# A change to a kernel

A Trainium2 kernel in raw Bass. Each change is traced through the code before it is run; then its result is given, and at the end why.

## The inputs

From the reference program:

~~~python
kernel_name = 'mk_decoder_postln_d2_seqx_r8_8a0f2f'
~~~

The reference program's inputs, by name, type and shape:

~~~text
x: float32 [16, 64, 256]
ctx_2048: float32 [16, 64, 256]
mask_BxS2_ik0: int32 [16, 64]
L0_attn_Wq: float32 [256, 256]
L0_attn_Wk: float32 [64, 256]
L0_attn_Wv: float32 [64, 256]
L0_attn_memory: float32 [64, 64]
L0_attn_memory_norm: float32 [64, 1]
L0_attn_memory_weight: float32 [1]
L0_xattn_Wq: float32 [64, 64]
L0_xattn_bq: float32 [64]
L0_xattn_Wk: float32 [64, 64]
L0_xattn_bk: float32 [64]
L0_xattn_Wv: float32 [64, 64]
L0_xattn_bv: float32 [64]
L0_xattn_Wo: float32 [64, 64]
L0_xattn_bo: float32 [64]
L0_ffn_rw1: float32 [256, 128]
L0_ffn_rw2: float32 [128, 8]
L0_ffn_w1: float32 [8, 256, 1024]
L0_ffn_b1: float32 [8, 1024]
L0_ffn_w2: float32 [8, 1024, 256]
L0_ffn_b2: float32 [8, 256]
L1_attn_Wq: float32 [256, 256]
L1_attn_Wk: float32 [256, 256]
L1_attn_Wv: float32 [256, 256]
L1_attn_Wo: float32 [256, 256]
L1_attn_Wb: float32 [256, 16]
L1_xattn_Wq: float32 [256, 256]
L1_xattn_bq: float32 [256]
L1_xattn_Wk: float32 [256, 256]
L1_xattn_bk: float32 [256]
L1_xattn_Wv: float32 [256, 256]
L1_xattn_bv: float32 [256]
L1_xattn_Wo: float32 [256, 256]
L1_xattn_bo: float32 [256]
L1_xattn_ln_gamma: float32 [256]
L1_xattn_ln_beta: float32 [256]
L1_xattn_residual_scale: float32 []
L1_ffn_gate_weight: float32 [64, 256]
L1_ffn_inv_mapping: int32 [8, 8]
L1_ffn_mask_up_W: float32 [8, 256, 8]
L1_ffn_gate_W: float32 [8, 176, 256]
L1_ffn_gate_qa: float32 [8, 8, 8, 256]
L1_ffn_gate_qb: float32 [8, 8, 176, 8]
L1_ffn_gate_scale: float32 [8, 176]
L1_ffn_up_W: float32 [8, 176, 256]
L1_ffn_up_qa: float32 [8, 8, 8, 256]
L1_ffn_up_qb: float32 [8, 8, 176, 8]
L1_ffn_up_scale: float32 [8, 176]
L1_ffn_down_W: float32 [8, 256, 176]
L1_ffn_down_qa: float32 [8, 8, 8, 176]
L1_ffn_down_qb: float32 [8, 8, 256, 8]
L1_ffn_down_scale: float32 [8, 256]
L1_ffn_sh_gate_W: float32 [352, 256]
L1_ffn_sh_up_W: float32 [352, 256]
L1_ffn_sh_down_W: float32 [256, 352]
~~~

## The kernel

This version passes the check below. Parts that the changes do not touch are left out, as marked.

~~~python
from contextlib import ExitStack
import numpy as np
import concourse.bass as bass
from concourse import mybir
F32 = mybir.dt.float32
F16 = mybir.dt.float16
BF16 = mybir.dt.bfloat16
I32 = mybir.dt.int32
ALU = mybir.AluOpType
ACT = mybir.ActivationFunctionType
AX = mybir.AxisListType
P = 128
B, S, D = 16, 64, 256
NT = B * S // P
KC = D // P
# ... lines 16 to 20 left out
HX, DHX = 8, 8
# ... lines 22 to 24 left out
H1, DH1 = 16, 16
CH, CHUNKS = 16, 4
E1, FX, KX, RX, I1, TOP1 = 64, 8, 8, 8, 176, 6
TAIL = I1 - P
# ... lines 29 to 31 left out
PACKS = {
# ... lines 33 to 37 left out
               ("before", P, (P,)), ("full_tiles", P, (NT,)), ("tile_no", P, (ROW_TILES,))],
# ... lines 39 to 55 left out
    return sum(int(np.prod(shape)) for _, _, shape in parts)
def views(ap, parts):
    out, at = {}, 0
    for name, rows, shape in parts:
# ... lines 60 to 67 left out
    def __init__(self, sem, base=0, before=None):
        self.sem, self.n, self.base, self.before = sem, base, base, before
    def by(self, instruction):
        instruction.then_inc(self.sem, 1)
        self.n += 1
        return self.n
class Arena:
    def __init__(self, tensor, size):
        self.t, self.size, self.at = tensor, size, 0
    def take(self, *shape, dtype=F32):
        n = int(np.prod(shape))
        words = n if dtype in (F32, I32, mybir.dt.uint32) else (n + 1) // 2
        words += words % 2
        assert self.at + words <= self.size, (self.at, words)
        v = self.t[:, self.at:self.at + words]
        if dtype != F32:
            v = v.bitcast(dtype)
        v = v[:, 0:n]
        self.at += words
        if len(shape) == 2:
            v = v.rearrange("p (a b) -> p a b", b=shape[1])
        elif len(shape) == 3:
            v = v.rearrange("p (a b c) -> p a b c", b=shape[1], c=shape[2])
        elif len(shape) == 4:
            v = v.rearrange("p (a b c d) -> p a b c d", b=shape[1], c=shape[2], d=shape[3])
        return v
def wide(ap, axis, n):
    v = ap.unsqueeze(axis)
    shape = list(v.shape)
    shape[axis] = n
    return v.to_broadcast(shape)
def build(nc, a):
    ctx = ExitStack()
    with ctx:
# ... lines 102 to 104 left out
        def again(name, old, total):
            renamed.append((name, Signal(old.sem, total, old)))
            return renamed[-1][1]
        ARENA, BEYOND = 48000, 5200
        arena = Arena(ctx.enter_context(nc.sbuf_tensor("arena", [P, ARENA + BEYOND], F32)), ARENA)
        psum = ctx.enter_context(nc.psum_tensor("psum", [P, 8 * BANK], F32))
        def bank(i, n=1):
            return psum[:, i * BANK:(i + n) * BANK]
# ... lines 113 to 117 left out
        ctok = arena.take(NT, D)
        mean_var = arena.take(NT, 2)
        stats = arena.take(NT, 6)
# ... lines 121 to 126 left out
        dve_step, act_step, pool_step = signal("dve_step"), signal("act_step"), signal("pool_step")
        xt_ps, xt_sb = signal("xt_ps"), signal("xt_sb")
        x_norm, ln_var, ln_std = signal("x_norm"), signal("ln_var"), signal("ln_std")
        out_done = signal("out_done")
        less_mean = signal("less_mean")
        arena.at = keep
# ... lines 133 to 138 left out
        AM = 4
        am = arena.take(AM, D)
# ... lines 141 to 151 left out
        arena.at = both_at
# ... lines 153 to 163 left out
        s0_ps, s0_ready, t0_ps, pt0_ready, o0_ps, ov0_sb, ot0_ps, o0_read, xa_ready = (
            signal(n) for n in ("s0_ps", "s0_ready", "t0_ps", "pt0_ready", "o0_ps", "ov0_sb", "ot0_ps",
                                "o0_read", "xa_ready"))
        arena.at = keep
# ... lines 168 to 184 left out
        pj_ps, qr_ready, rep_ps, hi_ready, st_ready = (
            signal(n) for n in ("pj_ps", "qr_ready", "rep_ps", "hi_ready", "st_ready"))
        x0_ready = signal("x0_ready")
        vx_ps, vx_sb, selm_ready = signal("vx_ps"), signal("vx_sb"), signal("selm_ready")
# ... lines 189 to 195 left out
        arena.at = keep
# ... lines 197 to 235 left out
        arena.at = w2_at
# ... lines 237 to 239 left out
        arena.at = w1_at
        w1_tile = arena.take(2, KC, I0)
        assert mid0_at <= w1_at
        back = w1_tile.rearrange("p r k i -> p (r k i)").rearrange("p (n d) -> p n d", d=D)
        at = columns(PACKS["consts"][:[n for n, _, _ in PACKS["consts"]].index("angles")])
# ... lines 245 to 251 left out
        lanes_ready = signal("lanes_ready")
        r1_ps, r1_sb, lg_ps, p_exp, p_sub = (
            signal(n) for n in ("r1_ps", "r1_sb", "lg_ps", "p_exp", "p_sub"))
        marks_ready, cnt_ps, wc_ready, wct_ps, wct_sb = (
            signal(n) for n in ("marks_ready", "cnt_ps", "wc_ready", "wct_ps", "wct_sb"))
        b1_gelu, ce_ps, b1_spread, ceb_sb, const_read = (
# ... lines 258 to 275 left out
        arena.at = w_a1_at
        w_a1 = arena.take(columns(PACKS["w_attn1"]))
        a1 = views(w_a1, PACKS["w_attn1"])
        arena.at = keep
        first1_at = arena.at
        qk1 = arena.take(NT, 2 * D)
        kp1 = arena.take(2, KC, B * S)
        arena.at = first1_at
        ti1, nd1 = arena.take(2, CH, CHUNKS * CH), arena.take(CH, CHUNKS * CH)
        arena.at = first1_at
# ... lines 286 to 293 left out
        vz1 = arena.t[:, ARENA:ARENA + NT * (D + H1)].rearrange("p (j c) -> p j c", c=D + H1)
        assert NT * (D + H1) <= BEYOND - KC * B * S
# ... lines 296 to 306 left out
        sq1 = kw1 = na1[:, CHUNKS - 1, B * KC - 4:, :].rearrange("p u x -> p (u x)").rearrange("p (a d) -> p a d", a=2)
        end1_at = arena.at
        arena.at = na1_at
# ... lines 310 to 314 left out
        arena.at = end1_at
        rk1 = arena.take(NT, H1)
        std1 = arena.take(NT, H1)
        beta1 = arena.take(NT, H1)
        mx1 = arena.take(2, 8)
        rs1 = arena.take(2, H1)
# ... lines 321 to 327 stand in the diff
        POOL_FROM = 6
        spread1 = std1.rearrange("p j h -> p (j h)")
        (pj1_ps, pj1_sb, ss_part, ss_ready, ss_std, bz_exp, turned1, tr1_ps, ft_sb, kb1_ready, a1_ps,
         sm_ready, sm_exp, pt_ps, pt_sb, vb1_ps, vb1_sb, o1_ps, on1_ready, ot1_ps,
         ot1_sb, y1_ps, y1_read, blank1) = (signal(n) for n in (
# ... lines 333 to 338 stand in the diff
        causal_ready = again("causal_ready", selm_ready, 2)
        g1_ps = again("g1_ps", ontx_ps, B)
# ... lines 341 to 347 left out
        mx_ready = again("mx_ready", lanes_ready, 2)
        sm_pool = again("sm_pool", marks_ready, 2)
# ... lines 350 to 359 left out
        arena.at = mid0_at
# ... lines 361 to 364 left out
        arena.at = w2_at - columns(PACKS["w_route0"]) - 2 - B * P
        assert low0_at <= arena.at
        v_kept = arena.take(B, P)
        arena.at = w_a1_at - KC * B * S
# ... lines 369 to 389 left out
        arena.at = keep
        q5 = arena.take(KC, B * S)
        assert arena.at <= ft1_at
        arena.at = ft1_at
        w_x1 = arena.take(columns(PACKS["w_xattn1"]))
        x1 = views(w_x1, PACKS["w_xattn1"])
        kb5 = arena.take(B, KC, 2, S)
        assert arena.at <= xv1_at
        arena.at = xv1_at
        vb5 = arena.take(B, 8, 34)
        s5, pt5 = arena.take(2, 2, 2 * D), arena.take(2, 2 * D)
        mask5 = arena.take(B, dtype=I32)
        attend5, off5 = arena.take(B), arena.take(B)
        FIRST5 = 5
        on5, ot5 = arena.take(2, D), arena.take(2, KC, P)
        rs5 = arena.take(2, H1)
# ... lines 406 to 411 stand in the diff
             "mask_in", "k5_in", "v5_in", "k5_out", "v5_out", "vb5_ready", "kq5_ps", "kq5_sb", "v5_ps", "v5_sb", "blank5", "kb5_ready", "b5_ps",
             "s5_ready", "pt5_ready", "o5_ps", "on5_ready", "ot5_ps", "ot5_sb", "y5_ps", "y5_read", "x_beta"))
        w_f1_at = ARENA - columns(PACKS["w_ffn1"]) - 2 * columns(EXPERT)
        assert end5 <= w_f1_at
        arena.at = w_f1_at
        k5, v5 = arena.take(KC, B * S), arena.take(B, P)
        assert arena.at <= end1_at
        arena.at = w_f1_at
# ... lines 420 to 422 left out
        arena.at = keep
# ... lines 424 to 427 left out
        map_i, map_f = arena.take(FX * KX, dtype=I32), arena.take(FX * KX)
# ... lines 429 to 458 left out
        p6_sub = again("p6_sub", qr_ready, 2 * NT)
        wd6_ready = again("wd6_ready", st_ready, 2 * B)
        sel6_ready = again("sel6_ready", vx_sb, NT + 1)
# ... lines 462 to 468 left out
        scaled6 = signal("scaled6")
        tail_blank = signal("tail_blank")
# ... lines 471 to 477 stand in the diff
        sh_silu = again("sh_silu", otx_sb, B)
        mid_act = again("mid_act", elu_exp, 1)
# ... lines 480 to 497 left out
        def bank_free(pe, key):
            if ring[key] >= 4:
                before = order[ring[key] - 4]
                if before in by_dve:
# ... lines 502 to 511 stand in the diff
        @block.sync
        def _(sp):
# ... lines 514 to 517 left out
            late = columns(PACKS["consts"][:[n for n, _, _ in PACKS["consts"]].index("selmax")])
            sp.dma_start(w_x0, a["w_xattn0"]).then_inc(loaded["w_xattn0"].sem, 16)
            sp.dma_start(ctok, a["ctx"].rearrange("(j p) d -> p j d", p=P)).then_inc(loaded["ctx"].sem, 16)
# ... lines 521 to 524 left out
            sp.wait_ge(x_norm.sem, NT)
# ... lines 526 to 528 left out
            sp.wait_ge(x_norm.sem, 2 * NT)
            sp.dma_start(a["rows"].rearrange("(j p) d -> p j d", p=P), x).then_inc(rows_out.sem, 16)
# ... lines 531 to 559 left out
            sp.dma_start(a["kept"][0], k_kept.rearrange("p k n -> p (k n)")).then_inc(k5_out.sem, 16)
            sp.wait_ge(v5_sb.sem, 4)
            sp.dma_start(a["kept"][1], v_kept.rearrange("p b x -> p (b x)")).then_inc(v5_out.sem, 16)
            sp.wait_ge(xv1_blank.sem, xv1_blank.base + 1)
            sp.wait_ge(pj1_sb.sem, NT)
# ... lines 565 to 569 left out
            for part, (first, end) in enumerate(((0, CH), (CH, KC * B - 4))):
                sp.wait_ge(na_act.sem, na_act.base + end // 2)
                sp.wait_ge(na_dve.sem, na_dve.base + end // 2)
                for chunk in range(1, CHUNKS):
                    rows = slice(32 * chunk, 32 * chunk + CH)
                    sp.dma_start(na1[rows, 0, first:end, :], na1[rows, chunk, first:end, :]).then_inc(gather_dma.sem, 16)
# ... lines 576 to 591 left out
            sp.wait_ge(x_norm.sem, 4 * NT)
# ... lines 593 to 604 left out
            for f in range(FX):
                if f == 2:
                    sp.wait_ge(x_norm.sem, 5 * NT)
# ... lines 608 to 624 left out
            sp.wait_ge(x_norm.sem, NT * 5 + 2)
# ... lines 626 to 630 left out
        def _(pool):
            def do(instruction, s=pool_step):
                pool.wait_ge(s.sem, s.by(instruction))
# ... lines 634 to 657 left out
            pool.wait_ge(x_norm.sem, NT)
# ... lines 659 to 661 left out
            pool.wait_ge(x_norm.sem, 2 * NT)
            do(pool.memset(b1_cols, 0.0))
            pool.wait_ge(b1_gelu.sem, 1)
# ... lines 665 to 694 left out
            pool.wait_ge(x_norm.sem, 3 * NT)
            pool.wait_ge(k5_out.sem, 16)
            pool.wait_ge(v5_out.sem, 16)
            for keys in kbt1:
# ... lines 699 to 704 stand in the diff
            do(pool.memset(ti1.rearrange("p g j x -> p (g j x)"), 0.0))
            do(pool.memset(spread1, 0.0))
# ... lines 707 to 716 left out
            for group in GROUP_ORDER:
                units = slice(UNITS * group, UNITS * group + UNITS)
# ... lines 719 to 721 left out
            for chunk in (2, 3):
                rows = slice(32 * chunk, 32 * chunk + 32)
                do(pool.tensor_copy(na1[rows, chunk, :, :].rearrange("p u (h i) -> p (u h) i", i=CH),
                                    wide(c["ident"][rows, 32 * chunk:32 * chunk + CH], 1, B * KC * 8)), unit_pool)
            for n in range(POOL_FROM, 2 * NT):
# ... lines 727 to 729 left out
                do(pool.tensor_tensor(out=sm, in0=raw1(W_ORDER[n]).rearrange("p (h t) -> p h t", t=S),
                                      in1=wide(mx1[:, n % 2, :], 2, S), op=ALU.subtract), sm_pool)
# ... lines 732 to 745 left out
            for i in range(4):
# ... lines 747 to 750 left out
                for r in range(2):
                    rows = slice(64 * r, 64 * r + 64)
                    do(pool.tensor_tensor(
                        out=vb5[rows, 4 * i:4 * i + 4, :, 17 * r:17 * r + DH1],
                        in0=v5[rows, 4 * i:4 * i + 4, :].rearrange("p b (q c) -> p b q c", c=DH1),
                        in1=wide(x1["bv"][rows, :].rearrange("p (q r c) -> p q r c", r=2, c=DH1)[:, :, r, :], 1, 4),
                        op=ALU.add), vb5_ready)
            for j in range(NT):
                pool.wait_ge(xt_ps.sem, 2 * NT + j + 1)
                x_beta.by(pool.tensor_tensor(out=x[:, j, :], in0=x[:, j, :], in1=x1["beta"], op=ALU.add))
            pool.wait_ge(x_norm.sem, 5 * NT)
            do(pool.memset(wm6.rearrange("p a n -> p (a n)"), 0.0))
            do(pool.memset(ha6.rearrange("p a n -> p (a n)"), 0.0), tail_blank)
            for n in range(STEPS):
# ... lines 765 to 767 left out
                cols = slice(half * BANK, (half + 1) * BANK)
                for i, (kind, rows) in enumerate((("g", slice(0, P)), ("silu", slice(64, 64 + TAIL)))):
# ... lines 770 to 773 left out
        def _(pe):
            ident = c["ident"]
            def keep_clock(count, spare, eye=ident):
                for _ in range(count):
                    pe.matmul(bank(spare), eye, wide(eye, 1, BANK // P), start=True, stop=True)
            def turn_x(use, tiles=range(NT)):
                for j in tiles:
                    t = (use - 1) * NT + j
                    pe.wait_ge(x_norm.sem, NT * (XT_AFTER[use] - 1) + j + 1)
                    if t >= 2:
                        pe.wait_ge(xt_sb.sem, t - 1)
# ... lines 785 to 790 stand in the diff
                pe.wait_ge(loaded[("x", "x_late")[n]].sem, 16)
                if u >= 2:
# ... lines 793 to 809 left out
            def project(u):
# ... lines 811 to 815 left out
                if side == "q":
                    pe.wait_ge(x_norm.sem, j + 1)
                if u >= 2:
                    pe.wait_ge(qr_ready.sem, u - 1)
                src = ctok if side == "k" else x
                pj_ps.by(pe.matmul(bank(u % 2)[:, 0:D], x0["w" + side], src[:, j, :], start=True, stop=True))
# ... lines 822 to 830 stand in the diff
                            rows = slice(64 * p, 64 * p + 64)
                            last = pe.matmul(replicated(u, p)[:, g * D:(g + 1) * D], w[rows, g, :], qr[rows, u % 2, i, :],
# ... lines 833 to 835 left out
            def output_bias_x():
                pe.wait_ge(qr_ready.sem, NT)
                for h in range(2):
                    last = pe.matmul(bank(0)[S * h:S * h + S, 0:1], x0["wo"][0:S, :], x0["bv"][0:S, :], start=True, stop=True)
                vx_ps.by(last)
            def values_in_x(j):
# ... lines 842 to 848 stand in the diff
                pe.wait_ge(kb_ready.sem, b // 2 + 1)
                if b >= 2:
                    pe.wait_ge(s0_ready.sem, b - 1)
                for pair in range(2):
                    for r in range(2):
                        for e in range(2):
                            rows = slice(64 * e + 32 * r, 64 * e + 32 * r + 32)
# ... lines 856 to 860 left out
            def memory0(j):
                if j >= 4 and j % 2 == 0:
                    pe.wait_ge(mem_read.sem, j - 2)
                for pair in range(2):
                    for e in range(2):
                        rows = slice(64 * e, 64 * e + 64)
# ... lines 867 to 871 left out
            def turn_scores0(b):
                pe.wait_ge(s0_ready.sem, b + 1)
# ... lines 874 to 902 left out
            for u in range(NT + 1):
# ... lines 904 to 908 left out
                    replicate(u - 1)
                if 4 <= u < 6:
# ... lines 911 to 917 stand in the diff
            scores0(0)
            pe.wait_ge(v_sb.sem, 4)
# ... lines 920 to 929 stand in the diff
                memory0(j)
            pe.wait_ge(mem_read.sem, 6)
            scores0(1)
            pe.wait_ge(vx_sb.sem, NT + 1)
# ... lines 934 to 967 left out
            def less_max(b, h, n):
                r0, _, _ = head_rows(h)
# ... lines 970 to 1026 left out
            pe.wait_ge(st_ready.sem, 4 * NT)
# ... lines 1028 to 1133 left out
            pe.wait_ge(marks_ready.sem, 1)
            pe.matmul(bank(6)[:, 0:E0 * (NT + 1)], c["before"], both[:, :, 1:NT + 2], start=True, stop=False)
            pe.wait_ge(marks_ready.sem, 2)
# ... lines 1137 to 1144 left out
            for half in range(2):
                pe.wait_ge(lanes_ready.sem, half + 1)
# ... lines 1147 to 1153 left out
            pe.wait_ge(wc_ready.sem, 1)
# ... lines 1155 to 1175 left out
            def project5(u):
# ... lines 1177 to 1181 left out
                w, src = (kv1["wk"], ct5) if u < 4 else (x1["wq"], xt)
                for k in range(KC):
                    last = pe.matmul(bank(kq_bank(u)), w[:, k, m * P:(m + 1) * P],
                                     src[:, k, n * BANK:(n + 1) * BANK], start=(k == 0), stop=(k == KC - 1))
                kq5_ps.by(last)
            def project_v5(i):
                if i >= 2:
                    pe.wait_ge(v5_sb.sem, i - 1)
                for b in range(4 * i, 4 * i + 4):
                    for r in range(2):
                        for k in range(KC):
                            last = pe.matmul(bank(4 + i % 2)[64 * r:64 * r + 64, (b % 4) * P:(b % 4 + 1) * P],
                                             ct5[:, k, b * S:(b + 1) * S],
                                             kv1["wv"][:, k, :].rearrange("p (q r c) -> p q r c", r=2, c=DH1)[:, :, r, :],
# ... lines 1196 to 1206 left out
            for j in range(NT):
# ... lines 1208 to 1210 left out
                if j == 2:
                    turn_x(2, range(4, NT))
# ... lines 1213 to 1218 stand in the diff
                for k in range(KC):
                    last = pe.matmul(bank(3 + 2 * (j % 2))[:, 0:D + H1], xt[:, k, j * P:(j + 1) * P], a1["wvb"][:, k, :],
                                     start=(k == 0), stop=(k == KC - 1))
                pj1_ps.by(last)
            def turn_heads1(j):
# ... lines 1224 to 1226 left out
                for half, parts in enumerate(((qk1[:, j, 0:D], kw1[:, j % 2, :]), (qk1[:, j, D:2 * D],))):
                    if j >= 1:
                        pe.wait_ge(ft_sb.sem, 2 * (j - 1) + half + 1)
                    for n, src in enumerate(parts):
                        for k in range(KC):
                            last = pe.transpose(bank(6 + half)[:, (2 * n + k) * P:(2 * n + k + 1) * P],
                                                src[:, k * P:(k + 1) * P], ident)
# ... lines 1234 to 1400 left out
            def scores5(j):
                pe.wait_ge(kb5_ready.sem, 2 * j + 2)
                if j >= 2:
                    pe.wait_ge(s5_ready.sem, 2 * (j - 1))
                for i in range(2):
                    b = 2 * j + i
                    for k in range(KC):
                        for r in range(2):
                            for quad in range(4):
                                g, e = divmod(quad, 2)
                                rows, at = slice(32 * quad, 32 * quad + 32), ((i * KC + k) * 2 + r) * S
# ... lines 1412 to 1425 left out
            def turn_out5(j):
# ... lines 1427 to 1429 left out
                for k in range(KC):
                    last = pe.transpose(bank(0)[:, k * P:(k + 1) * P], on5[:, j % 2, k * P:(k + 1) * P], ident)
# ... lines 1432 to 1442 stand in the diff
                if j < NT:
                    values1(j)
# ... lines 1445 to 1600 left out
        def _(act):
            def do(instruction, s=act_step):
                act.wait_ge(s.sem, s.by(instruction))
            def copy_xt(use, tiles=range(NT)):
                for j in tiles:
                    t = (use - 1) * NT + j
                    act.wait_ge(xt_ps.sem, t + 1)
                    xt_sb.by(act.activation(xt[:, :, j * P:(j + 1) * P],
                                            bank(t % 2)[:, 0:D].rearrange("p (k n) -> p k n", k=KC), ACT.Copy))
            def ln_sqrt(part, lo=0, hi=NT):
                act.wait_ge(ln_var.sem, norm_no[part] + 1)
                ln_std.by(act.activation(std[:, lo:hi], rstd[:, lo:hi], ACT.Sqrt))
            def normalise_x(tiles):
                for j in tiles:
                    x_norm.by(act.activation(x[:, j, :], x[:, j, :], ACT.Identity, scale=rstd[:, j:j + 1],
                                             bias=shift[:, j:j + 1]))
# ... lines 1617 to 1623 left out
            def hi_part(u):
                for p in range(2):
                    act.wait_ge(rep_ps.sem, 2 * u + p + 1)
                    if u >= 2:
                        act.wait_ge(st_ready.sem, 2 * (u - 2) + p + 1)
                    hi_ready.by(act.activation(hi16[:, u % 2, p, :], replicated(u, p), ACT.Copy))
            def keep_v0(i):
# ... lines 1631 to 1634 left out
                src = bank(2 + i)[:, 0:8 * 32].rearrange("p (b c) -> p b c", c=DH0)
                for r in range(2):
                    rows = slice(64 * r, 64 * r + 64)
                    dst = vb0[rows, 8 * i:8 * i + 8, :, CH * r:CH * r + DH0].rearrange("p b q c -> p (b q) c")
                    v_sb.by(act.activation(dst, src[rows, :, :], ACT.Identity, scale=gate0[rows, 3:4]))
# ... lines 1640 to 1655 left out
            vx_sb.by(act.activation(bo_x, bank(0)[:, 0:1], ACT.Identity, bias=x0["bo"]))
            act.wait_ge(pool_step.sem, 7)
            for n in range(NT):
# ... lines 1659 to 1665 stand in the diff
                if b >= 2:
                    act.wait_ge(o0_ps.sem, b - 1)
                pt0_ready.by(act.activation(pt0[:, b % 2, :, :].rearrange("p a b -> p (a b)"), bank(4, 2), ACT.Exp,
                                            scale=float(DH0) ** -0.5))
            def keep_values0(b):
# ... lines 1671 to 1675 left out
                ov0_sb.by(act.activation(ov0[:, b // 2 % 2, :, (b % 2) * S:(b % 2 + 1) * S],
                                         bank(6)[:, (b % 2) * D:(b % 2 + 1) * D].rearrange("p (g s) -> p g s", g=NQ), ACT.Copy))
# ... lines 1678 to 1682 left out
            ln_sqrt("0")
            act.wait_ge(less_mean.sem, 1)
            normalise_x(range(NT))
            for u in range(NT, 2 * NT):
                hi_part(u)
            def copy_max(b):
# ... lines 1689 to 1691 left out
                nmtx_sb.by(act.activation(nmtx[:, b % 2, :], bank(6).bitcast(BF16)[:, 2 * D:3 * D], ACT.Copy))
# ... lines 1693 to 1747 left out
            def keep_project5(u):
                n, m = u // 2 % 2, u % 2
                act.wait_ge(kq5_ps.sem, u + 1)
                dst, bias = (k_kept, kv1["bk"]) if u < 4 else (q5, x1["bq"])
                kq5_sb.by(act.activation(dst[:, m, n * BANK:(n + 1) * BANK], bank(kq_bank(u)), ACT.Identity,
                                         bias=bias[:, m:m + 1]))
            def keep_v5(i):
                act.wait_ge(v5_ps.sem, i + 1)
                v5_sb.by(act.activation(v_kept[:, 4 * i:4 * i + 4, :].rearrange("p b x -> p (b x)"), bank(4 + i % 2), ACT.Copy))
# ... lines 1757 to 1761 left out
            ln_sqrt("2a", 0, 4)
            act.wait_ge(less_mean.sem, 2)
            normalise_x(range(3))
            copy_xt(2, range(2))
            normalise_x(range(3, 4))
            keep_v5(3)
            copy_xt(2, range(2, 4))
            ln_sqrt("2b", 4, NT)
            for j in range(NT):
# ... lines 1771 to 1780 stand in the diff
            act.wait_ge(pj1_sb.sem, NT)
            bz_exp.by(act.activation(beta1, vz1[:, :, D:], ACT.Exp, scale=-1.0))
            act.wait_ge(k5_out.sem, 16)
            act.wait_ge(v5_out.sem, 16)
            def keep_products(m):
                for r in range(2):
                    act.wait_ge(g1_ps.sem, g1_ps.base + 4 * m + r + 1)
                    na_act.by(act.activation(
                        na1[:, :, 4 * m:4 * m + 4, 32 * r:32 * r + 32],
                        bank((4 * m + r) % 6).rearrange("p (c u x) -> p c u x", c=CHUNKS, u=4), ACT.Copy))
            for j in range(NT + 1):
                if j < NT:
                    act.wait_ge(tr1_ps.sem, 2 * j + 1)
                    act.activation(qt1[:, :, j * P:(j + 1) * P], bank(6)[:, 0:D].rearrange("p (k t) -> p k t", k=KC),
                                   ACT.Copy)
                    if j == 0:
                        act.wait_ge(pads_blank.sem, pads_blank.base + 2)
                    for k in range(KC):
                        last = act.activation(
                            kbt1[k][:, 2 * j:2 * j + 2, :, 0:CH].rearrange("p b c i -> p (b c) i"),
                            bank(6)[:, D + k * P:D + (k + 1) * P].rearrange("p (a i) -> p a i", i=CH), ACT.Copy)
                    ft_sb.by(last)
                    act.wait_ge(tr1_ps.sem, 2 * j + 2)
                    for e in range(2):
                        last = act.activation(kp1[:, e, :, j * P:(j + 1) * P],
# ... lines 1806 to 1859 left out
            for j in range(NT):
# ... lines 1861 to 1865 left out
                if j == 5:
                    ln_sqrt("3a", 0, 4)
                if j >= 6:
                    act.wait_ge(less_mean.sem, 3)
                    normalise_x(range(2 * j - 12, 2 * j - 10))
            copy_xt(3, range(0, 4))
            ln_sqrt("3b", 4, NT)
# ... lines 1873 to 1876 left out
            copy_xt(3, range(4, NT))
            for u in range(6, 8):
                keep_project5(u)
            def copy_out5(j):
# ... lines 1881 to 1883 left out
                ot5_sb.by(act.activation(ot5[:, j % 2, :, :], bank(0)[:, 0:D]
                                         .rearrange("p (k t) -> p k t", k=KC), ACT.Copy))
            for b in range(B):
                act.wait_ge(s5_ready.sem, 2 * (b // 2) + 2)
# ... lines 1888 to 1892 left out
                if b == B - 1:
                    ln_sqrt("4a", 0, FIRST5)
# ... lines 1895 to 1903 stand in the diff
            p6_exp.by(act.activation(prob6, prob6, ACT.Exp))
            def shared_silu(n, parts):
# ... lines 1906 to 1913 left out
            for i in range(2):
                act.wait_ge(wd6_ps.sem, wd6_ps.base + i + 1)
                wd6_sb.by(act.activation(wd6[0:E1, i * BANK:(i + 1) * BANK], bank(6 + i)[0:E1, :], ACT.Copy))
# ... lines 1917 to 1919 left out
            for i in range(2):
                act.wait_ge(wt6_ps.sem, wt6_ps.base + i + 1)
                wt6_sb.by(act.activation(wt6[0:FX * KX + FX, i * BANK:(i + 1) * BANK], bank(6 + i)[0:FX * KX + FX, :],
                                         ACT.Copy))
            shared_silu(1, parts6[1:])
            for n in range(STEPS):
                for i, (kind, src, dst) in enumerate((("g", slice(0, P), slice(0, P)),
                                                      ("t", slice(0, TAIL), slice(64, 64 + TAIL)))):
# ... lines 1928 to 1943 left out
        def _(dve):
            def do(instruction, s=dve_step):
                dve.wait_ge(s.sem, s.by(instruction))
            def each_tile(*steps):
                before = [0] * NT
                for step in steps:
                    for j in range(NT):
                        if before[j]:
                            dve.wait_ge(dve_step.sem, before[j])
                        before[j] = dve_step.by(step(j))
                dve.wait_ge(dve_step.sem, before[NT - 1])
            def tile_stats(j):
                do(dve.bn_stats(stats[:, j, :], x[:, j, :]))
                do(dve.bn_aggr(mean_var[:, j, :], stats[:, j, :]))
            def add_eps(lo, hi):
                do(dve.tensor_scalar(rstd[:, lo:hi], mean_var[:, lo:hi, 1], EPS, None, ALU.add), ln_var)
            def over_std(part, lo, hi):
                dve.wait_ge(ln_std.sem, norm_no[part] + 1)
                do(dve.reciprocal(rstd[:, lo:hi], std[:, lo:hi]))
            def less_means(lo, hi):
                do(dve.scalar_tensor_tensor(out=shift[:, lo:hi], in0=mean_var[:, lo:hi, 0], scalar=-1.0,
                                            in1=rstd[:, lo:hi], op0=ALU.mult, op1=ALU.mult), less_mean)
            def normalise_tiles(tiles):
                for j in tiles:
                    x_norm.by(dve.tensor_scalar(x[:, j, :], x[:, j, :], mean_var[:, j, 0:1], rstd[:, j:j + 1],
                                                ALU.subtract, ALU.mult))
            def normalise(part, use):
                add_eps(0, NT)
# ... lines 1972 to 1977 stand in the diff
            do(dve.tensor_scalar(gate0[:, 3:4], gate0[:, 2:3], -1.0, 1.0, ALU.mult, ALU.add), gate_ready)
            do(dve.tensor_scalar(a0["mem"][:, 0:DKV], a0["mem"][:, 0:DKV], gate0[:, 2:3], None, ALU.mult))
            def softmax0(b):
# ... lines 1981 to 1985 left out
                do(dve.tensor_tensor(out=sm0[:, b % 2, :].rearrange("p (h t) -> p h t", t=S), in0=scores,
                                     in1=wide(mx0[:, b % 2, :], 2, S), op=ALU.subtract), s0_ready)
            def finish0(j):
                dve.wait_ge(ot0_ps.sem, j + 1)
                src = bank(7).rearrange("p (h c) -> p h c", c=CH)
                do(dve.reciprocal(rs0, src[:, :, DH0]))
                if j >= 2:
                    dve.wait_ge(x0_ready.sem, j - 1)
                do(dve.tensor_tensor(out=t0[:, j % 2, :, :], in0=src[:, :, 0:DH0], in1=wide(rs0, 2, DH0), op=ALU.mult),
# ... lines 1995 to 2014 left out
            def memory_out0(m):
                dve.wait_ge(mem_ps.sem, 2 * m + 2)
                src = bank(2 + 4 * (m % 2), 2).rearrange("p (e x) -> p e x", e=2)[:, :, 0:260].rearrange("p e (j g c) -> p j g e c", j=2, g=2)
# ... lines 2018 to 2069 left out
            def divide_x(b):
                dve.wait_ge(otx_ps.sem, b + 1)
                src = bank(7)[:, 0:D].rearrange("p (t h c) -> p t h c", t=2, h=HX)
# ... lines 2073 to 2113 left out
            dve.wait_ge(x_norm.sem, 2 * NT)
# ... lines 2115 to 2218 left out
            for n in range(4):
                if n == 2:
                    over_std("2a", 0, 4)
                    less_means(0, 4)
                dve.wait_ge(back_in[n].sem, 32)
                for slot in range(2):
                    for j in (2 * n, 2 * n + 1):
                        last = dve_step.by(dve.scalar_tensor_tensor(
                            out=x[:, j, :], in0=back[:, slot * NT + j, :], scalar=prob[:, j, E0 + slot:E0 + slot + 1],
                            in1=x[:, j, :], op0=ALU.mult, op1=ALU.add))
                        dve.wait_ge(dve_step.sem, last - 1)
                dve.wait_ge(dve_step.sem, dve_step.n)
                for j in (2 * n, 2 * n + 1):
                    tile_stats(j)
                if n == 1:
                    add_eps(0, 4)
            add_eps(4, NT)
            over_std("2b", 4, NT)
            dve.wait_ge(x_norm.sem, 2 * NT + 4)
            normalise_tiles(range(4, NT))
# ... lines 2239 to 2262 stand in the diff
                for r in (2, 3):
                    dve.wait_ge(g1_ps.sem, g1_ps.base + 4 * m + r + 1)
# ... lines 2265 to 2267 left out
            for j in range(NT):
                if j >= 2:
                    dve.wait_ge(tr1_ps.sem, 2 * (j - 1))
                key = qk1[:, j, D:2 * D].rearrange("p (h c) -> p h c", c=DH1)
                do(dve.tensor_tensor(out=key, in0=key, in1=wide(rk1[:, j, :], 2, DH1), op=ALU.mult))
                do(dve.tensor_tensor(out=kw1[:, j % 2, :].rearrange("p (h c) -> p h c", c=DH1), in0=key,
                                     in1=wide(beta1[:, j, :], 2, DH1), op=ALU.mult), turned1)
# ... lines 2275 to 2279 left out
            for chunk in (1, 3):
                rows = slice(32 * chunk, 32 * chunk + 32)
# ... lines 2282 to 2284 left out
            invert1(dve, do, dve_step, 1)
# ... lines 2286 to 2314 left out
            for i in range(4):
                dve.wait_ge(vb1_ps.sem, i + 1)
                dve.wait_ge(blank1.sem, 3)
                src = bank(6 + i % 2).rearrange("p (q c) -> p q c", c=DH1)
# ... lines 2319 to 2321 left out
            def divide1(j):
                dve.wait_ge(o1_ps.sem, j + 1)
                src = bank(j % 2)[:, 0:H1 * 17].rearrange("p (h c) -> p h c", c=17)
                do(dve.reciprocal(rs1[:, j % 2, :], src[:, :, DH1]))
                if j >= 2:
                    dve.wait_ge(ot1_ps.sem, j - 1)
                do(dve.tensor_tensor(out=on1[:, j % 2, :].rearrange("p (h c) -> p h c", c=DH1),
                                     in0=src[:, :, 0:DH1], in1=wide(rs1[:, j % 2, :], 2, DH1), op=ALU.mult),
# ... lines 2330 to 2335 left out
            for j in range(NT + 2):
                if j < NT:
                    divide1(j)
                if j == 6:
                    over_std("3a", 0, 4)
                    less_means(0, 4)
                if j >= 2:
                    add1(j - 2)
                if j == 5:
                    add_eps(0, 4)
            add_eps(4, NT)
            over_std("3b", 4, NT)
            dve.wait_ge(x_norm.sem, 3 * NT + 4)
            normalise_tiles(range(4, NT))
            dve.wait_ge(mask_in.sem, 16)
            dve.wait_ge(loaded["w_xattn1"].sem, 16)
            do(dve.tensor_scalar(attend5, mask5, 0.5, float(DH1) ** -0.5, ALU.is_gt, ALU.mult))
# ... lines 2353 to 2358 stand in the diff
                r = rs5[:, j % 2, :]
                do(dve.tensor_scalar(r, src[:, :, DH1], 1.0 + 1e-8, None, ALU.mult))
                do(dve.reciprocal(r, r))
                if j >= 2:
                    dve.wait_ge(ot5_ps.sem, j - 1)
                do(dve.tensor_tensor(out=on5[:, j % 2, :].rearrange("p (h c) -> p h c", c=DH1),
# ... lines 2365 to 2376 stand in the diff
                tile_stats(j)
            LIMIT5 = 50.0 * float(DH1) ** 0.5
            for j in range(NT):
# ... lines 2380 to 2382 left out
                for g in range(2):
                    s5_ready.by(dve.tensor_scalar(s5[:, j % 2, g, :], bank(2 + 2 * (j % 2) + g), LIMIT5, -LIMIT5,
# ... lines 2385 to 2389 left out
            add_eps(0, FIRST5)
# ... lines 2391 to 2393 left out
            over_std("4a", 0, FIRST5)
            add_delta(0)
            add_delta(1)
# ... lines 2397 to 2414 stand in the diff
                n, c4 = divmod(m, len(SHARED))
                rows = SHARED[c4]
# ... lines 2417 to 2430 left out
            do(dve.tensor_tensor(out=prob6, in0=logits6, in1=wide(top6[:, :, 0], 2, E1), op=ALU.subtract), p6_sub)
# ... lines 2432 to 2442 left out
            dve.wait_ge(p6_exp.sem, p6_exp.base + 1)
# ... lines 2444 to 2488 left out
            def hidden6(n, i):
                kind, src, rows = (("u", slice(0, P), P), ("t", slice(64, 64 + TAIL), TAIL))[i]
# ... lines 2491 to 2583 left out
    for name, rows, shape in parts:
# ... lines 2585 to 2587 left out
def chunks(w, rows=P):
# ... lines 2589 to 2674 left out
    for name, rows in (("rows", B * S), ("returned", 2 * B * S + ROW_TILES * P)):
# ... lines 2676 to 2681 left out
~~~

## The check

Each version is built for the chip and then run in the instruction-level simulator with its race detector on. The run must end, and the outputs must be finite and agree with the reference within bounds. A version can fail by a data race, a semaphore race, a deadlock, NaN or inf, wrong values, a read of memory that it has not written, or a refusal by the build. The simulator fills memory that was never written with NaN and refuses most reads of bytes that still belong to an earlier tile.

## Change 1, to the kernel above

~~~diff
--- before.py
+++ after.py
@@ -321,7 +321,7 @@
         ident1, causal1 = arena.take(P, dtype=BF16), arena.take(S, dtype=BF16)
         assert arena.at <= w_a1_at
         flat_xt = xt.rearrange("p k n -> p (k n)")
-        turn_a, turn_b = (kp1[:, 0, k, 0:2 * D] for k in range(KC))
+        turns1 = [[kp1[:, e, k, 0:2 * D] for k in range(KC)] for e in range(2)]
         sm1 = flat_xt[:, 0:4 * D].rearrange("p (a d) -> p a d", a=2)
         term1 = flat_xt[:, 4 * D:5 * D]
         in_order1 = flat_xt[:, 6 * D:6 * D + S]
@@ -333,6 +333,9 @@
              "pj1_ps", "pj1_sb", "ss_part", "ss_ready", "ss_std", "bz_exp", "turned1", "tr1_ps", "ft_sb",
              "kb1_ready", "a1_ps", "sm_ready", "sm_exp", "pt_ps", "pt_sb",
              "vb1_ps", "vb1_sb", "o1_ps", "on1_ready", "ot1_ps", "ot1_sb", "y1_ps", "y1_read", "blank1"))
+        squared = again("squared", lanes_ready, 2)
+        rope_read = again("rope_read", marks_ready, 2)
+        rope_done = again("rope_done", wc_ready, 1)
         xv1_blank = again("xv1_blank", v_ps, 2)
         xv1_in = again("xv1_in", kb_ready, NT)
         pads_blank = again("pads_blank", o0_read, 8)
@@ -406,6 +409,7 @@
         delta5 = arena.take(NT, D)
         scale5 = arena.take(2)
         bo5 = arena.take(D)
+        thirds5, each5 = arena.take(D, dtype=BF16), arena.take(P, dtype=BF16)
         end5 = arena.at
         (mask_in, k5_in, v5_in, k5_out, v5_out, vb5_ready, kq5_ps, kq5_sb, v5_ps, v5_sb, blank5, kb5_ready, b5_ps, s5_ready, pt5_ready, o5_ps,
          on5_ready, ot5_ps, ot5_sb, y5_ps, y5_read, x_beta) = (signal(n) for n in (
@@ -471,7 +475,7 @@
         mid_dve = again("mid_dve", v_sb, 4)
         qb6_ready = again("qb6_ready", mem_read, NT)
         out6_read = again("out6_read", gate_ready, 1)
-        p6_exp = again("p6_exp", less_mean, 3)
+        p6_exp = again("p6_exp", less_mean, 4)
         wd6_sb = again("wd6_sb", hi_ready, 2 * B)
         m6_exp = again("m6_exp", nmtx_sb, B)
         wt6_sb = again("wt6_sb", ptx_ready, B * PAIRS)
@@ -502,10 +506,12 @@
                     pe.wait_ge(mid_dve.sem, mid_dve.base + by_dve[before] + 1)
                 else:
                     pe.wait_ge(mid_act.sem, mid_act.base + by_act[before] + 1)
-        NORM_PARTS = ["0", "1a", "1b", "2a", "2b", "3a", "3b", "4a", "4b", "5a", "5b", "6a", "6b"]
+        NORM_PARTS = ["0", "1a", "1b", "2a", "2b", "3a", "3b", "4a", "5a", "4b", "5b", "6a", "6b"]
         norm_no = {name: n for n, name in enumerate(NORM_PARTS)}
         def replicated(u, p):
-            return bank(4 + p if u < NT else 4 + 2 * (u % 2) + p)
+            return bank(4 + 2 * (u % 2) + p)
+        def sum_bank5(j):
+            return bank(1 if j < NT - 2 else 2 * (j - NT + 3))
         def kq_bank(u):
             return 6 + u % 2 if u >= 6 else 2 + u % 2
         block = ctx.enter_context(nc.Block())
@@ -699,6 +705,9 @@
                 do(pool.memset(keys[:, :, :, CH:32], 0.0), pads_blank)
             pool.tensor_copy(ident1, c["ident"])
             do(pool.tensor_copy(causal1, c["causal"]), causal_ready)
+            for j in range(NT):
+                pool.wait_ge(rope_read.sem, rope_read.base + j + 1)
+                rope_done.by(pool.tensor_tensor(out=qk1[:, j, :], in0=turns1[j % 2][0], in1=turns1[j % 2][1], op=ALU.add))
             for j in range(2):
                 keys_by_parity(j)
             pool.wait_ge(tr1_ps.sem, NT)
@@ -785,6 +794,10 @@
                     for k in range(KC):
                         last = pe.transpose(bank(t % 2)[:, k * P:(k + 1) * P], x[:, j, k * P:(k + 1) * P], ident)
                     xt_ps.by(last)
+            warm = am[:, 0:2, :].rearrange("p a d -> p (a d)")
+            pe.wait_ge(dve_step.sem, 1)
+            for _ in range(4):
+                pe.matmul(bank(7), warm[:, 0:P], warm, start=True, stop=True)
             pe.wait_ge(loaded["w_attn0"].sem, 16)
             def project0(u):
                 n, pair = PROJECT0[u]
@@ -822,9 +835,8 @@
             def replicate(u):
                 pe.wait_ge(qr_ready.sem, u + 1)
                 for p in range(2):
-                    back = 1 if u <= NT else 2
-                    if u >= back:
-                        pe.wait_ge(st_ready.sem, 2 * (u - back) + p + 1)
+                    if u >= 2:
+                        pe.wait_ge(st_ready.sem, 2 * (u - 2) + p + 1)
                 for g in range(2):
                     for i, w in enumerate((c["rep"], c["rep_turned"])):
                         for p in range(2):
@@ -842,7 +854,7 @@
                 for p in range(2):
                     for sc in range(2):
                         at = j % 4 * P + sc * S
-                        last = pe.matmul(bank(4 + 2 * (j // 4) + p)[:, at:at + S], ctok[64 * p:64 * p + 64, j, sc * P:(sc + 1) * P],
+                        last = pe.matmul(bank(4 + p)[:, at:at + S], ctok[64 * p:64 * p + 64, j, sc * P:(sc + 1) * P],
                                          x0["wv"][64 * p:64 * p + 64, :], start=True, stop=True)
                 vx_ps.by(last)
             def scores0(b):
@@ -911,7 +923,7 @@
                     project_v0(u - 4)
                 if u == NT:
                     output_bias_x()
-            pe.wait_ge(qr_ready.sem, NT)
+            pe.wait_ge(st_ready.sem, 2 * NT - 2)
             for j in range(NT // 2, NT):
                 values_in_x(j)
             pe.wait_ge(vx_sb.sem, 1)
@@ -920,10 +932,10 @@
             pe.wait_ge(elu_ready.sem, 1)
             memory0(0)
             memory0(1)
-            pe.wait_ge(vx_sb.sem, 1 + NT // 2)
+            pe.wait_ge(st_ready.sem, 2 * NT)
             memory0(2)
             memory0(3)
-            pe.wait_ge(st_ready.sem, 2 * NT)
+            pe.wait_ge(vx_sb.sem, 1 + NT // 2)
             for j in range(NT // 2):
                 values_in_x(j)
             for j in range(4, NT):
@@ -1213,6 +1225,7 @@
                 pe.wait_ge(xt_sb.sem, NT + min(j + 2, NT))
                 if j >= 2:
                     pe.wait_ge(pj1_sb.sem, j - 1)
+                    pe.wait_ge(rope_read.sem, rope_read.base + j - 1)
                 for k in range(KC):
                     pe.matmul(bank(2 + 2 * (j % 2)), xt[:, k, j * P:(j + 1) * P], a1["wqk"][:, k, :],
                               start=(k == 0), stop=(k == KC - 1))
@@ -1432,11 +1445,14 @@
                 ot5_ps.by(last)
             def out5(j):
                 pe.wait_ge(ot5_sb.sem, j + 1)
-                if j >= 1:
+                if 1 <= j < NT - 2:
                     pe.wait_ge(y5_read.sem, j)
+                elif j >= NT - 2:
+                    pe.wait_ge(s5_ready.sem, 2 * j + 2)
+                pe.matmul(sum_bank5(j)[:, 0:D], each5[0:96, :], thirds5[0:96, :], start=True, stop=False)
                 for k in range(KC):
-                    last = pe.matmul(bank(1)[:, 0:D], ot5[:, j % 2, k, :], x1["wo"][:, k, :],
-                                     start=(k == 0), stop=(k == KC - 1))
+                    last = pe.matmul(sum_bank5(j)[:, 0:D], ot5[:, j % 2, k, :], x1["wo"][:, k, :],
+                                     start=False, stop=(k == KC - 1))
                 y5_ps.by(last)
             pe.wait_ge(pt_sb.sem, 2 * NT)
             for j in range(NT + 2):
@@ -1659,7 +1675,7 @@
                 j = (n + NT // 2) % NT
                 act.wait_ge(vx_ps.sem, n // 4 * 4 + 5)
                 dst = vx[:, 2 * j:2 * j + 2, :, :, :].rearrange("p a s q (h c) -> p a (s q) h c", c=16)[:, :, :, 0:4:3, 0:DHX]
-                src = bank(4 + 2 * (j // 4), 2).rearrange("p (a x) -> p a x", a=2)[:, :, j % 4 * P:(j % 4 + 1) * P]
+                src = bank(4, 2).rearrange("p (a x) -> p a x", a=2)[:, :, j % 4 * P:(j % 4 + 1) * P]
                 vx_sb.by(act.activation(dst, src.rearrange("p a (x h c) -> p a x h c", h=2, c=DHX), ACT.Copy))
             def keep_probs0(b):
                 act.wait_ge(t0_ps.sem, b + 1)
@@ -1771,10 +1787,9 @@
                 if j == 2:
                     copy_xt(2, range(4, NT))
                 act.wait_ge(pj1_ps.sem, j + 1)
-                act.activation(qk1[:, j, :], bank(2 + 2 * (j % 2)), ACT.Copy)
                 if j >= 2:
                     act.wait_ge(ss_part.sem, j - 1)
-                act.activation(sq1[:, j % 2, :], bank(2 + 2 * (j % 2))[:, D:2 * D], ACT.Square)
+                squared.by(act.activation(sq1[:, j % 2, :], bank(2 + 2 * (j % 2))[:, D:2 * D], ACT.Square))
                 pj1_sb.by(act.activation(vz1[:, j, :], bank(3 + 2 * (j % 2))[:, 0:D + H1], ACT.Copy))
             act.wait_ge(ss_ready.sem, 1)
             ss_std.by(act.activation(std1, rk1, ACT.Sqrt))
@@ -1895,9 +1910,14 @@
                 if b % 2 == 1 and b >= 3:
                     copy_out5(b // 2 - 1)
             copy_out5(NT - 1)
+            ln_sqrt("5a", 0, 4)
             ln_sqrt("4b", FIRST5, NT)
-            ln_sqrt("5a", 0, 4)
-            copy_xt(4, range(0, 4))
+            act.wait_ge(less_mean.sem, 4)
+            for j in range(4):
+                normalise_x([j])
+                if j >= 2:
+                    copy_xt(4, [j - 2])
+            copy_xt(4, range(2, 4))
             ln_sqrt("5b", 4, NT)
             copy_xt(4, range(4, NT))
             act.wait_ge(p6_sub.sem, p6_sub.base + 1)
@@ -1972,6 +1992,7 @@
                 over_std(part, 0, NT)
                 normalise_tiles(range(NT))
                 dve.wait_ge(x_norm.sem, (use + 1) * NT)
+            do(dve.memset(am[:, 0:2, :].rearrange("p a d -> p (a d)"), 1.0))
             dve.wait_ge(gate_exp.sem, 1)
             do(dve.tensor_scalar(gate0[:, 1:2], gate0[:, 0:1], 1.0, None, ALU.add))
             do(dve.reciprocal(gate0[:, 2:3], gate0[:, 1:2]))
@@ -2239,24 +2260,29 @@
             dve.wait_ge(x_norm.sem, 3 * NT)
             half = DH1 // 2
             for j in range(NT):
-                dve.wait_ge(pj1_sb.sem, j + 1)
+                dve.wait_ge(squared.sem, squared.base + j + 1)
                 do(dve.tensor_reduce(rk1[:, j, :], sq1[:, j % 2, :].rearrange("p (h c) -> p h c", c=DH1), AX.X,
                                      ALU.add), ss_part)
                 if j == NT - 1:
                     do(dve.tensor_scalar(rk1, rk1, 1e-6, None, ALU.add), ss_ready)
-                src, ta, tb = (v.rearrange("p (h c) -> p h c", c=DH1) for v in (qk1[:, j, :], turn_a, turn_b))
+                if j == 1:
+                    dve.wait_ge(k5_out.sem, 16)
+                    dve.wait_ge(v5_out.sem, 16)
+                if j >= 2:
+                    dve.wait_ge(rope_done.sem, rope_done.base + j - 1)
+                ta, tb = (v.rearrange("p (h c) -> p h c", c=DH1) for v in turns1[j % 2])
+                src = bank(2 + 2 * (j % 2)).rearrange("p (h c) -> p h c", c=DH1)
                 dve.tensor_tensor(out=ta, in0=src, in1=wide(c["cos1"], 1, 2 * H1), op=ALU.mult)
                 dve.tensor_tensor(out=tb[:, :, 0:half], in0=src[:, :, half:DH1],
                                   in1=wide(c["sin1"][:, 0:half], 1, 2 * H1), op=ALU.mult)
                 do(dve.tensor_tensor(out=tb[:, :, half:DH1], in0=src[:, :, 0:half],
-                                     in1=wide(c["sin1"][:, half:DH1], 1, 2 * H1), op=ALU.mult))
-                do(dve.tensor_tensor(out=qk1[:, j, :], in0=turn_a, in1=turn_b, op=ALU.add))
+                                     in1=wide(c["sin1"][:, half:DH1], 1, 2 * H1), op=ALU.mult), rope_read)
             dve.wait_ge(ss_std.sem, 1)
             do(dve.reciprocal(rk1, std1))
             dve.wait_ge(bz_exp.sem, 1)
-            do(dve.tensor_scalar(beta1, beta1, 1.0, None, ALU.add))
+            do(dve.tensor_scalar(beta1, beta1, 1.0, 0.5, ALU.add, ALU.mult))
             do(dve.reciprocal(beta1, beta1))
-            do(dve.tensor_scalar(beta1, beta1, 2.0, None, ALU.mult))
+            dve.wait_ge(rope_done.sem, rope_done.base + NT)
             dve.wait_ge(k5_out.sem, 16)
             dve.wait_ge(v5_out.sem, 16)
             def keep_last_products(m):
@@ -2353,6 +2379,14 @@
             do(dve.tensor_scalar(off5, attend5, 50.0 * float(DH1) ** 0.5, -50.0, ALU.mult, ALU.add))
             do(dve.tensor_scalar(scale5[:, 0:1], x1["scale"], 0.0, 0.3, ALU.max, ALU.min))
             do(dve.tensor_scalar(bo5, x1["bo"], scale5[:, 0:1], None, ALU.mult))
+            do(dve.tensor_scalar(x1["wo"], x1["wo"], scale5[:, 0:1], None, ALU.mult))
+            do(dve.memset(each5, 1.0 / 32))
+            do(dve.tensor_copy(thirds5[0:96, :], bo5[0:96, :]))
+            for first in (32, 64):
+                for at in range(first, 96, 32):
+                    rows = slice(at, at + 32)
+                    do(dve.tensor_tensor(out=bo5[rows, :], in0=bo5[rows, :], in1=thirds5[rows, :], op=ALU.subtract))
+                    do(dve.tensor_copy(thirds5[rows, :], bo5[rows, :]))
             def divide5(j):
                 dve.wait_ge(o5_ps.sem, 2 * j + 2)
                 src = bank(6 + j % 2)[:, 0:H1 * 17].rearrange("p (h c) -> p h c", c=17)
@@ -2365,12 +2399,10 @@
                                      in0=src[:, :, 0:DH1], in1=wide(r, 2, DH1), op=ALU.mult), on5_ready)
             def delta_stats(j):
                 dve.wait_ge(y5_ps.sem, j + 1)
-                do(dve.scalar_tensor_tensor(out=delta5[:, j, :], in0=bank(1)[:, 0:D],
-                                            scalar=scale5[:, 0:1], in1=bo5, op0=ALU.mult, op1=ALU.add), y5_read)
-                do(dve.bn_stats(stats[:, j, :], delta5[:, j, :]))
+                do(dve.bn_stats(stats[:, j, :], sum_bank5(j)[:, 0:D]))
                 do(dve.bn_aggr(mean_var[:, j, :], stats[:, j, :]))
-                do(dve.scalar_tensor_tensor(out=delta5[:, j, :], in0=delta5[:, j, :], scalar=mean_var[:, j, 0:1],
-                                            in1=x1["gamma"], op0=ALU.subtract, op1=ALU.mult))
+                do(dve.scalar_tensor_tensor(out=delta5[:, j, :], in0=sum_bank5(j)[:, 0:D], scalar=mean_var[:, j, 0:1],
+                                            in1=x1["gamma"], op0=ALU.subtract, op1=ALU.mult), y5_read)
             def add_delta(j):
                 do(dve.scalar_tensor_tensor(out=x[:, j, :], in0=delta5[:, j, :], scalar=rstd[:, j:j + 1],
                                             in1=x[:, j, :], op0=ALU.mult, op1=ALU.add))
@@ -2397,18 +2429,18 @@
             delta_stats(NT - 2)
             add_delta(2)
             add_delta(3)
+            add_eps(0, 4)
             delta_stats(NT - 1)
             add_eps(FIRST5, NT)
-            add_eps(0, 4)
+            over_std("5a", 0, 4)
+            less_means(0, 4)
             add_delta(4)
             over_std("4b", FIRST5, NT)
-            over_std("5a", 0, 4)
-            for j in range(4):
-                normalise_tiles([j])
-                if j >= 1:
-                    add_delta(4 + j)
+            for j in range(FIRST5, NT):
+                add_delta(j)
             add_eps(4, NT)
             over_std("5b", 4, NT)
+            dve.wait_ge(x_norm.sem, 4 * NT + 4)
             normalise_tiles(range(4, NT))
             dve.wait_ge(x_norm.sem, 5 * NT)
             def shared_hidden(m):
~~~

### Trace

1. Hunks in order.
 - 321: `turns1[e][k]` views `kp1[:, e, k, 0:512]`, in place of `turn_a`, `turn_b` (e = 0 only).
 - 333: three reused semaphores: `squared` on `lanes_ready` base 2, `rope_read` on `marks_ready` base 2, `rope_done` on `wc_ready` base 1.
 - 406: `thirds5`, `each5` (BF16).
 - 471: `p6_exp` base 3 to 4.
 - 502: `NORM_PARTS` order, `replicated` banks, `sum_bank5`.
 - 699: Pool does the rope add into `qk1`.
 - 785 and 1972: warm-up matmuls in bank 7 on `am`, set by a DVE memset.
 - 822, 842, 911, 920, 1659: replicate waits and `values_in_x` banks 4 and 5.
 - 1213, 1771, 2239: rope reads PSUM directly; ACT no longer copies `qk1`.
 - 1432, 2353, 2365: the cross-attention output bias goes through the PE.
 - 1895, 2397: tail normalisation split between ACT and DVE.

2. The renamed semaphores. `again` makes `Signal(old.sem, total, old)`, whose count starts at `total`, on the same hardware semaphore. The new lines are `squared = again("squared", lanes_ready, 2)` and `rope_read = again("rope_read", marks_ready, 2)`. Does another live name sit on those two at the same base? The unchanged code, a few lines further on, has `mx_ready = again("mx_ready", lanes_ready, 2)` and `sm_pool = again("sm_pool", marks_ready, 2)`. No hunk rewrites either line. So `squared` and `mx_ready` both count from 2 on one semaphore, and so do `rope_read` and `sm_pool`.

3. Values by hand. `lanes_ready` ends at 2. ACT's `squared.by(...)` runs for j = 0..7: the semaphore goes 3, 4, ... 10. DVE's waits `squared.base + j + 1` are 3 to 10 and are met properly. Later DVE writes the row maxima `mx1`; its instruction lines are left out, but `mx_ready` starts at Python count 2, so its first `by` returns 3. The semaphore already stands at 10. Any wait on `mx_ready` for the first eight maxima (3..10) is met before its maximum is written, and later waits are met eight increments early.

4. The same for `marks_ready`. DVE's third rope product carries `rope_read`, eight times: 2 to 10. Pool then runs `do(pool.tensor_tensor(out=sm, ... in1=wide(mx1[:, n % 2, :], 2, S), op=ALU.subtract), sm_pool)` for n = 6..15. Here `do` is printed: `pool.wait_ge(s.sem, s.by(instruction))`. For n = 6 it waits for 3 with the semaphore at 10 or more, so it does not wait for its own subtraction. At n = 15 `sm_pool.n` is 12; the semaphore would be 20 after all ten.

5. Does anything else order the `mx1` accesses? Pool reads `mx1[:, n % 2, :]`, which another engine fills; lines 727-729, before the subtract, are left out, and the name made for that handoff is `mx_ready`. Even if they wait on `mx_ready.base + k`, the wait proves only that a square from the projection stage finished. With two alternating slots, the write of maximum n+2 and the read of maximum n also depend on this handshake. On the chip the same would hold within DVE: the Trainium skill's VectorE page states that the DRAIN does not make a same-engine read-after-write safe, so a maximum guarded by a `do` on `mx_ready` would be unordered too if the next DVE subtract read it. Consumers of `sm` on `sm_pool` (ACT's Exp) would equally start before Pool has written. This leads to unordered accesses to `mx1` and `sm1`.

6. Could it be a semaphore race instead? The eight `squared` increments all precede the softmax stage: DVE waits for each of them before it moves on to `turned1`, which the later stages depend on. So value 3 is always met by the same increment; the early pass is deterministic and the ordering is simply missing. That makes memory accesses race rather than the wait ambiguous, though a detector could also name the mixed engines.

7. A build check? `renamed` keeps `before`, presumably for a comparison of the old total with the base; that code is left out. `lanes_ready` total 2 fits both names, so such a comparison would not see the pair.

8. Rope buffers. `turns1[1]` at j = 1 waits for `k5_out` and `v5_out` first. At j = 2 DVE waits `rope_done` base + 1, so Pool has read `turns1[0]`. PE reuses bank 2 at j = 2 only after `pj1_sb` 1 and `rope_read` base + 1. ACT's Square on bank 2 ends before DVE reads it, through `squared`. `turned1` work starts after `rope_done` base + 8. All closed.

9. `values_in_x`. Tiles 4..7 use banks 4 and 5 after `st_ready` 14, i.e. u = 0..6, whose last user of bank 4 is u = 6; u = 7 sits on 6 and 7. Tiles 0..3 rewrite the same columns after `vx_sb` 5, four copies beyond the bias. Closed. `memory0(2)` follows `st_ready` 16.

10. Warm-up. The memset is the first `do` on `dve_step`, so `dve_step` 1 is it. Later writers of `am` are in left-out lines.

11. Bias through the PE. Rows 0-31 hold bf16(bo5); rows 32-63 the bf16 of the remainder; rows 64-95 of the second remainder. 96 rows times 1/32 give the sum of three parts. Operands are both BF16; the start flag is on this first matmul. `sum_bank5(6)` is bank 2, `(7)` is bank 4; `s5_ready` 14 and 16 close DVE's reads of them. `y5_read` now sits on the last PSUM read. Sound.

12. Norm order. DVE issues `add_eps` as 4a, (0,4) for 5a, then 4b; ACT takes 5a then 4b; `norm_no` gives 8 and 9. `less_mean` reaches 4, matching `p6_exp` base 4. `x_norm` gets 4 from ACT and 4 from DVE. Closed.

13. Weighing. The reuse of `lanes_ready` and `marks_ready` under two live names with one base removes the order on `mx1` and `sm1` on every schedule. The forecast is a data race in the delta-layer softmax; wrong values or a semaphore complaint are the lesser possibilities.

Verdict before the run: it fails with a data race (chance of passing: 8 in 100).

### Result

The version failed with a data race.

~~~text
RaceCondition: Single-core race (core 0)
WRITE(arena) without proper synchronization with prior op WRITE(arena) which is Activation instruction #569, but this WRITE is only synchronized with Activation instructions through #557.
Prior Instruction I-9787 : ACT Activation wait:S[marks_ready]>=3 out=[dt.float32@arena_set+2048:[[53200, 128], [1, 512]]] in=[dt.float32@arena_set+2048:[[53200, 128], [1, 512]], 0, 0.25, 0] func=ActivationFunctionType.Exp  update:S[sm_exp]++1
Current Instruction I-1133 :  PL TensorTensor wait:S[pt_ps]>=5 out=[dt.float32@arena_set+2048:[[53200, 128], [1, 512]]] in=[dt.float32@arena_set+16558:[[53200, 128], [1, 512]], dt.float32@arena_set+45614:[[53200, 128], [1, 8], [0, 64]]] op=AluOpType.subtract  update:S[marks_ready]++1
~~~

## Trying a fix

Steps 2 to 5 found it: ACT's Exp I-9787 passes `marks_ready` >= 3 on a `rope_read` increment, so Pool's subtract I-1133 is unordered with it. `sm_pool` and its twin `mx_ready` need bases after the eight rope counts, at `2 + NT`, chained to `rope_read` and `squared`.

~~~diff
--- before.py
+++ after.py
@@ -349,6 +349,6 @@
         gather_last = again("gather_last", yx_read, B)
         parity_act = again("parity_act", p_exp, 1)
-        mx_ready = again("mx_ready", lanes_ready, 2)
-        sm_pool = again("sm_pool", marks_ready, 2)
+        mx_ready = again("mx_ready", squared, 2 + NT)
+        sm_pool = again("sm_pool", rope_read, 2 + NT)
         ti1_blank = again("ti1_blank", lg_ps, 1)
         unit_pool = again("unit_pool", p_sub, 1)
~~~

`squared` and `rope_read` each end at 10, and the new names start there, so the first maximum and the first Pool subtraction are counted as 11. DVE has waited for all squares and Pool for all rope reads before incrementing. Left-out waits likely use `.base`. The risks are a left-out literal count, another left-out name on `wc_ready`, or a later fault that this race hid; a pass is more likely. Chance of passing: 80 in 100.

The patched version passed the check.

The run confirms that both names can follow the rope counts on their semaphores, with the build, order and values accepted; the patched version was not run on a chip. The patch cures the fault and gives up no part of the change. The `mx_ready` line was mended with it, but neither line was tested alone, and that the waits use `.base` was a guess at left-out lines, which the pass supports. No other printed place needs mending.

## Why change 1 failed

The deciding rule comes from the code: a name laid over an old semaphore must start from a total that includes each earlier user's increments, because a wait for at least a count does not ask who raised it. Before the change nothing printed raised `marks_ready` between its old total of 2 and Pool's first subtract.

A run on the chip is exposed too: the Trainium skill's architecture overview says engines run in parallel and synchronise only through semaphores, so Exp could process old bytes (not run).

The trace in hindsight. The forecast of a data race was right. Steps 2 to 4 decided it and hold, and step 5 foresaw that ACT's Exp would start before Pool had written.

Step 5's remark on `mx1` and DVE rested on left-out lines. The message does not show that pair, though the double claim on `lanes_ready` is printed and the patched version removes it. Step 7 guessed at unseen code; the run got past the build to this race. The pass of the patched version shows no failure from steps 8 to 12 in the simulator.

To carry over. When a change lays a new signal name over an old semaphore with a base count, search every other name laid over that semaphore. Check that the increments of each earlier user are counted in the next one's base, and that they are ordered before the next one's own increments. Here the eight `rope_read` increments were ordered before Pool's first subtract, but `sm_pool` still had base 2.
